# Token-mixing output copies and key-bias adds moved from the Vector engine to the Scalar engine, with new waits and positions in both programs

A Trainium2 kernel in raw Bass, reviewed for correctness before it was run.

## The reference

~~~python
import numpy as np
import jax
import jax.numpy as jnp
def _softmax(x, axis=-1):
    return jax.nn.softmax(x, axis=axis)
def _gelu(x):
    return jax.nn.gelu(x, approximate=True)
def _silu(x):
    return jax.nn.silu(x)
def _sigmoid(x):
    return jax.nn.sigmoid(x)
def _layernorm(x, axis=-1, eps=1e-05):
    m = jnp.mean(x, axis=axis, keepdims=True)
    v = jnp.var(x, axis=axis, keepdims=True)
    return (x - m) / jnp.sqrt(v + eps)
def _scatter_add(tgt, idx, src, axis=0):
    return tgt.at[idx].add(src)
def _segment_sum(src, seg, n):
    return jax.ops.segment_sum(src, seg, n)
kernel_name = 'mk_vit_tower_d1_tok_img1024_r4_d5178e'
def setup_inputs(seed: int=0):
    np.random.seed(seed)
    _w = jnp.asarray
    def _rec_inputs():
        import jax
        import jax.numpy as jnp
        _rk = jax.random.key(seed)
        x = -0.000125008 + 0.999885 * jax.random.normal(jax.random.fold_in(_rk, 1), (4, 512, 256, 4), jnp.float32)
        return x
    x = _rec_inputs()
    def _L0_tok_setup():
        import jax, jax.numpy as jnp
        import numpy as np
        key = jax.random.key(seed)
        k1, k2, k3 = jax.random.split(key, 3)
        B, H, I, O, Dp1 = (4, 512, 256, 256, 4)
        x = jax.random.normal(k1, (B, H, I, Dp1), dtype=jnp.float32)
        weight = 0.1 * jax.random.normal(k2, (O, Dp1), dtype=jnp.float32)
        weighted_sum = 0.1 * jax.random.normal(k3, (O, I), dtype=jnp.float32)
        return {'x': x, 'weight': weight, 'weighted_sum': weighted_sum}
    _L0_tok_all = _L0_tok_setup()
    _L0_tok_in = {k: v for k, v in _L0_tok_all.items() if k in ('weight', 'weighted_sum')}
    del _L0_tok_all
    def _L0_attn_setup():
        import jax, jax.numpy as jnp
        import numpy as np
        DIM = 256
        HEADS = 16
        HEAD_DIM = DIM // HEADS
        K = 13
        NS = K // 2
        SCALE = HEAD_DIM ** (-0.5)
        key = jax.random.key(seed)
        ks = jax.random.split(key, 5)
        B, L = (2, 1024)
        x = jax.random.normal(ks[0], (B, L, DIM), jnp.float32)
        qkv_w = jax.random.normal(ks[1], (3 * DIM, DIM), jnp.float32) * 0.02
        qkv_b = jnp.zeros((3 * DIM,), jnp.float32)
        rpb = jax.random.normal(ks[2], (HEADS, 2 * K - 1), jnp.float32) * 0.02
        proj_w = jax.random.normal(ks[3], (DIM, DIM), jnp.float32) * 0.02
        proj_b = jnp.zeros((DIM,), jnp.float32)
        return dict(x=x, qkv_w=qkv_w, qkv_b=qkv_b, rpb=rpb, proj_w=proj_w, proj_b=proj_b)
    _L0_attn_all = _L0_attn_setup()
    _L0_attn_in = {k: v for k, v in _L0_attn_all.items() if k in ('qkv_w', 'qkv_b', 'rpb', 'proj_w', 'proj_b')}
    del _L0_attn_all
    def _L0_ffn_setup():
        import jax, jax.numpy as jnp
        import numpy as np
        DM = 256
        NEXPERTS = 32
        EXPERTSETS = 4
        EXPERTSIZE = 32
        BATCH, SEQ = (4, 512)
        key = jax.random.key(seed)
        k0, k1, k2, k3 = jax.random.split(key, 4)
        scale = 0.02
        x = jax.random.normal(k0, (BATCH, SEQ, DM), jnp.float32)
        controller = jax.random.normal(k1, (DM, NEXPERTS, EXPERTSETS), jnp.float32) * scale
        f1 = jax.random.normal(k2, (DM, NEXPERTS, EXPERTSETS, EXPERTSIZE), jnp.float32) * scale
        bias = jnp.zeros((NEXPERTS, EXPERTSETS, EXPERTSIZE), jnp.float32)
        f2 = jax.random.normal(k3, (NEXPERTS, EXPERTSETS, EXPERTSIZE, DM), jnp.float32) * scale
        return {'x': x, 'controller': controller, 'f1': f1, 'bias': bias, 'f2': f2}
    _L0_ffn_all = _L0_ffn_setup()
    _L0_ffn_in = {k: v for k, v in _L0_ffn_all.items() if k in ('controller', 'f1', 'bias', 'f2')}
    del _L0_ffn_all
    return {'x': x, 'L0_tok_weight': _L0_tok_in['weight'], 'L0_tok_weighted_sum': _L0_tok_in['weighted_sum'], 'L0_attn_qkv_w': _L0_attn_in['qkv_w'], 'L0_attn_qkv_b': _L0_attn_in['qkv_b'], 'L0_attn_rpb': _L0_attn_in['rpb'], 'L0_attn_proj_w': _L0_attn_in['proj_w'], 'L0_attn_proj_b': _L0_attn_in['proj_b'], 'L0_ffn_controller': _L0_ffn_in['controller'], 'L0_ffn_f1': _L0_ffn_in['f1'], 'L0_ffn_bias': _L0_ffn_in['bias'], 'L0_ffn_f2': _L0_ffn_in['f2']}
def reference(x, L0_tok_weight, L0_tok_weighted_sum, L0_attn_qkv_w, L0_attn_qkv_b, L0_attn_rpb, L0_attn_proj_w, L0_attn_proj_b, L0_ffn_controller, L0_ffn_f1, L0_ffn_bias, L0_ffn_f2):
    import jax
    import jax.numpy as jnp
    def _L0_tok_ref(x, weight, weighted_sum):
        import jax, jax.numpy as jnp
        import numpy as np
        return jnp.einsum('bhid,oi,od->bho', x, weighted_sum, weight)
    def _L0_attn_ref(x, qkv_w, qkv_b, rpb, proj_w, proj_b):
        import jax, jax.numpy as jnp
        import numpy as np
        DIM = 256
        HEADS = 16
        HEAD_DIM = DIM // HEADS
        K = 13
        NS = K // 2
        SCALE = HEAD_DIM ** (-0.5)
        B, L, C = x.shape
        qkv = (x @ qkv_w.T + qkv_b).reshape(B, L, 3, HEADS, HEAD_DIM).transpose(2, 0, 3, 1, 4)
        q, k, v = (qkv[0] * SCALE, qkv[1], qkv[2])
        i = jnp.arange(L)
        ni = jnp.clip(i - NS, 0, L - K)
        pi = NS + jnp.where(i < NS, NS - i, 0) + jnp.where(i + NS >= L, L - i - 1 - NS, 0)
        j = jnp.arange(K)
        nbr = ni[:, None] + j[None, :]
        bidx = pi[:, None] + j[None, :]
        kg = k[:, :, nbr, :]
        vg = v[:, :, nbr, :]
        attn = jnp.einsum('bhld,bhlkd->bhlk', q, kg) + rpb[:, bidx][None]
        attn = jax.nn.softmax(attn, axis=-1)
        out = jnp.einsum('bhlk,bhlkd->bhld', attn, vg)
        out = out.transpose(0, 2, 1, 3).reshape(B, L, C)
        return out @ proj_w.T + proj_b
    def _L0_ffn_ref(x, controller, f1, bias, f2):
        import jax, jax.numpy as jnp
        import numpy as np
        DM = 256
        NEXPERTS = 32
        EXPERTSETS = 4
        EXPERTSIZE = 32
        BATCH, SEQ = (4, 512)
        B, L, d = x.shape
        t = controller.shape[1]
        g = L // t
        grouped = x.reshape(B, g, t, d)
        logits = jnp.einsum('bgtd,des->bgtes', grouped, controller)
        tie = jnp.linspace(0.0, 1e-06, t, dtype=logits.dtype).reshape(t, 1, 1)
        logits = logits + tie
        perm = (logits == jnp.max(logits, axis=-3, keepdims=True)).astype(x.dtype)
        perm = jax.lax.stop_gradient(perm)
        dispatched = jnp.einsum('bgtd,bgtes->bgesd', grouped, perm)
        inner = jax.nn.relu(jnp.einsum('bgesd,desf->bgesf', dispatched, f1) + bias)
        intermediate = jnp.einsum('bgesf,esfd->bgesd', inner, f2)
        out = jnp.einsum('bgesd,bgtes->bgtd', intermediate, perm)
        return out.reshape(B, L, d)
    h = _L0_tok_ref(x, L0_tok_weight, L0_tok_weighted_sum)
    h = h + _L0_attn_ref(_layernorm(h, axis=-1), L0_attn_qkv_w, L0_attn_qkv_b, L0_attn_rpb, L0_attn_proj_w, L0_attn_proj_b)
    h = h + _L0_ffn_ref(_layernorm(h, axis=-1), L0_ffn_controller, L0_ffn_f1, L0_ffn_bias, L0_ffn_f2)
    return h
_drawn_inputs = setup_inputs
def setup_inputs(seed=0):
    import zlib
    import numpy as np
    out = dict(_drawn_inputs(seed))
    spreads = {'L0_attn_qkv_b': (0.0, 0.1), 'L0_attn_proj_b': (0.0, 0.1), 'L0_ffn_bias': (0.0, 0.1)}
    factors = {'L0_attn_rpb': 7.167}
    for name, (base, spread) in spreads.items():
        noise = np.random.default_rng([zlib.crc32(name.encode()), seed]).standard_normal(out[name].shape)
        drawn = base * np.exp(spread * noise) if base else spread * noise
        out[name] = jnp.asarray(drawn.astype(out[name].dtype))
    for name, factor in factors.items():
        out[name] = (out[name] * factor).astype(out[name].dtype)
    return out
~~~

## The kernel before

This version passed the check below.

Parts that the change does not touch are left out, as marked.

~~~python
from contextlib import ExitStack
import numpy as np
import concourse.bass as bass
from concourse import mybir
F32 = mybir.dt.float32
F32R = mybir.dt.float32r
ALU = mybir.AluOpType
ACT = mybir.ActivationFunctionType
AX = mybir.AxisListType
P = 128
BATCH, SEQ, C, TAPS = 4, 512, 256, 4
TILES = SEQ // P
NT = BATCH * TILES
KIN = C * TAPS
HEADS, HD, WIN = 16, 16, 13
RPB = 2 * WIN - 1
BLK = 16
KEYS = 32
NBLK = SEQ // BLK
MASKED = -1.0e38
EPS = 1e-5
GROUP = 32
NG = BATCH * SEQ // GROUP
EXPERTS, FF = 128, 32
ROUND = 8
PREP = (3, 2)
# ... lines 27 to 29 left out
SBUF_FROM, SBUF_TO = 2 * 1024, 229344
# ... lines 31 to 36 left out
def build(nc, x, w_taps, w_sum, qkv_w, qkv_b, rpb, proj_w, proj_b, controller, f1, f_bias, f2, ties, out):
# ... lines 38 to 41 left out
    v_scratch = nc.dram_tensor("v_scratch", [SEQ, C], F32, kind="Internal").ap()
    tab_scratch = nc.dram_tensor("tab_scratch", [3, 2, BLK, 8, KEYS], F32, kind="Internal").ap()
    with ExitStack() as ctx:
        ctx.enter_context(nc.allow_non_contiguous_dma(reason="small weights and windows"))
        def sem(name):
            return ctx.enter_context(nc.semaphore(name))
        bank = [ctx.enter_context(nc.psum_tensor(f"bank{i}", [P, 512], F32)) for i in range(8)]
# ... lines 49 to 163 left out
        def high_in(b):
            return 5 + 6 * b
        def after(base, n):
            return base[0] + n, base[1] + n
        def jobs_in(b):
            return 5 + 8 * b, 4 + 9 * b, 4 + 8 * b, WIDE0 + 2 + 3 * b
        END01, END2, END3, ENDW = 32, 36, 32, WIDE0 + 12
        XN_TURNED = 31 + 2
# ... lines 172 to 176 left out
        def _(sp):
            def load_x(b, waits):
                for t in range(TILES):
                    if waits is not None:
                        sp.wait_ge(copied[1], waits + t + 1)
                    sp.dma_start(x_sb[:, t, :], x_d[4 * b + t, :, :] if isinstance(b, int) else
                                 x_d[bass.ds(4 * b + t, 1), :, :].rearrange("a p n -> (a p) n")).then_inc(x_loaded[t], 16)
            def spread_kv(b, jw, j2, j3, first):
                for i in (6, 7):
                    sp.wait_ge(copied[i], jw + 1)
                for g in range(4):
                    sp.dma_start(k_bd[32 * g:32 * g + 32, :, g, :], kT[32 * g:32 * g + 32, :, :]).then_inc(k_spread, 16)
                sp.wait_ge(copied[3], j3)
                if not first:
                    sp.wait_ge(v_spread, 128 * b)
                sp.dma_start(v_scratch.rearrange("(t p) c -> p t c", p=P), v_sb[:, :, :]).then_inc(v_written, 16)
                sp.wait_ge(v_written, 16 * (b + 1))
                for g in range(4):
                    rows = slice(32 * g, 32 * g + 32)
# ... lines 196 to 212 left out
            sp.dma_start(ctl_sb[:, :, :], controller.rearrange("(k p) e s -> p k (e s)", p=P)).then_inc(ctl_loaded, 16)
            sp.dma_start(qkv_bc[:, :], qkv_b.rearrange("(r p) -> p r", p=P)[:, 0:4]).then_inc(vec_loaded, 16)
            for a in range(2):
                sp.dma_start(v_bias[:, :].rearrange("p (g a c) -> p a g c", g=4, a=2)[:, a, :, :],
# ... lines 217 to 274 left out
        def _(pe):
            def room(i, job):
                if not (isinstance(job, int) and job == 0):
                    pe.wait_ge(copied[i], job)
            def turn4(i, job, sources):
                room(i, job)
                n = 0
                for s in sources:
                    k, m = s.shape[0], int(np.prod(s.shape[1:]))
                    last = nc.tensor.transpose(bank[i][0:m, n:n + k], s, ident[0:k, 0:k])
                    n += k
# ... lines 286 to 305 left out
            def token_products(t, base, j2, j3):
# ... lines 307 to 311 left out
                products(bank[i][:, 0:C], [(xT_high[:, s, k, :], xT_low[:, s, k, :], w_tok_high[:, k, :], w_tok_low[:, k, :])
                                           for k in range(8)]).then_inc(filled[i], 1)
            def turn_xn(b, j01, ready, rows=xn, first=0):
                pe.wait_ge(ready, 4 * (b + 1))
                for i in range(2):
                    turn4(i, PREP[i] + j01, [rows[:, first + t, i * P:(i + 1) * P] for t in range(TILES)])
            def wide(r, j01, jw):
                if r == 2:
                    for i in range(2):
                        pe.wait_ge(copied[i], PREP[i] + j01 + 1)
                room(4 + r, jw)
                products(bank[4 + r][:, :], [(w_qkv_high[:, k, r * P:(r + 1) * P], w_qkv_low[:, k, r * P:(r + 1) * P],
# ... lines 324 to 330 left out
            def scores(b, jw, tiles):
                if 0 in tiles:
                    pe.wait_ge(k_spread, 64 * (b + 1))
                    for i in (4, 5):
                        pe.wait_ge(copied[i], jw)
                for t in tiles:
                    room(4 + t, jw)
                    for n in range(4):
                        for c in range(4):
                            blk, half = 8 * t + 4 * (n // 2) + c, n % 2
                            last = nc.tensor.matmul(bank[4 + t][32 * c:32 * c + 32, n * P:(n + 1) * P],
                                                    q_eo[:, half, blk, :, :].rearrange("p a q -> p (a q)"),
                                                    k_bd[:, half, :, key_base(blk):key_base(blk) + KEYS],
                                                    start=True, stop=True, tile_position=(0, 32 * c))
                    last.then_inc(filled[4 + t], 1)
            def turn_probs(b, t, j01):
                pe.wait_ge(exp_done, 4 * b + t + 1)
                turn4(t % 2, PREP[t % 2] + j01 + t // 2, [score[:, t, n, :] for n in range(4)])
            def values(b, t, j01, jw):
                pe.wait_ge(copied[t % 2], PREP[t % 2] + j01 + t // 2 + 1)
                if t == 0:
                    pe.wait_ge(v_spread, 128 * (b + 1))
                room(4 + t, jw)
                for n in range(4):
                    for c in range(4):
                        blk, half = 8 * t + 4 * (n // 2) + c, n % 2
                        last = nc.tensor.matmul(bank[4 + t][32 * c:32 * c + 32, n * P:(n + 1) * P],
                                                probT[:, t % 2, n, 32 * c:32 * c + 32], v_bd[:, blk, :, half, :],
                                                start=True, stop=True, tile_position=(0, 32 * c))
                last.then_inc(filled[4 + t], 1)
            def turn_att(b, t, j2):
                pe.wait_ge(att_scaled, 4 * b + t + 1)
                turn4(2, j2 + t, [att[:, t, n, :] for n in range(2)])
            def out_proj(t, j2, j3):
# ... lines 365 to 368 left out
                last.then_inc(filled[3], 1)
            def route(b, j01, j2):
                for i in range(2):
                    pe.wait_ge(copied[i], PREP[i] + j01 + 1)
                room(2, j2)
                products(bank[2][:, :], [(ctl_high[:, k, :], ctl_low[:, k, :], xnT_high[:, k, :], xnT_low[:, k, :])
# ... lines 375 to 378 left out
            for i in range(4, 8):
                pe.wait_ge(copied[i], WIDE0)
            token_products(0, X0, 0, 0)
            turn_x(0, 2, X0)
# ... lines 383 to 388 left out
            turn_qkv_weights(2)
            turn4(1, PREP[1] + 3, [proj_sb[:, o, a * P:(a + 1) * P] for a in range(2) for o in range(2)])
            turn4(0, PREP[0] + 3, [f_bias_sb[0:32, :]])
            turn_xn(0, 4, xn_ready)
            for r in (2, 3, 0, 1):
                wide(r, 4, WIDE0)
            for t in range(TILES):
                value_rows(t, 2, 2)
            scores(0, WIDE0 + 1, (0, 1, 2))
            with pe.Fori(0, 3) as b:
                j01, j2, j3, jw = jobs_in(b)
                ja, j2a, j3a = j01 + 4, j2 + 2, j3 + 2
                x_jobs = after(PREP, j01)
                turn_x(b + 1, 0, x_jobs)
                scores(b, jw - 1, (3,))
                turn_x(b + 1, 1, x_jobs)
                token_products(0, x_jobs, j2, j3)
                turn_x(b + 1, 2, x_jobs)
                token_products(1, x_jobs, j2, j3)
                turn_x(b + 1, 3, x_jobs)
                token_products(2, x_jobs, j2, j3)
                turn_probs(b, 0, ja)
                turn_probs(b, 1, ja)
                token_products(3, x_jobs, j2, j3)
                values(b, 0, ja, jw)
                turn_probs(b, 2, ja)
# ... lines 415 to 455 left out
            def dispatch(t):
                pe.wait_ge(copied[t % 2], perm_job(t) + 1)
                pe.wait_ge(cur_ready, t + 1)
                for half in range(2):
                    k = 4 + 2 * (t % 2) + half
                    room(k, ENDW + t // 2)
                    cols = slice(half * P, (half + 1) * P)
                    nc.tensor.matmul(bank[k][:, :], x_cur_high[:, t % 4, cols], perm_bd[:, t % 2, :, :], start=True, stop=False)
                    nc.tensor.matmul(bank[k][:, :], x_cur_low[:, t % 4, cols], perm_bd[:, t % 2, :, :],
                                     start=False, stop=True).then_inc(filled[k], 1)
            turn_perm(0)
            turn_att(3, 3, 31)
# ... lines 468 to 497 left out
            for u in range(ROUND):
# ... lines 499 to 501 left out
                for i in range(4):
                    s, q = 4 * (u % 2) + i, 4 * u + i
                    f2_high = f2_high_a if q < 16 else f2_high_b
                    room(s, MIX0[s] + u // 2)
                    for half in range(2):
                        cols = slice(half * P, (half + 1) * P)
                        last = products(bank[s][:, half * C:(half + 1) * C],
                                        [(f2_high[:, q % 16, cols], f2_low[:, q, cols],
                                          inner_high[:, u % 2, i, :, :], inner_low[:, u % 2, i, :, :])])
                    last.then_inc(filled[s], 1)
            def turn_mixed(t):
                for a in range(2):
                    i = 4 * (t % 2) + a
                    turn4(i, COMB0[i] + t // 2, [interT[:, half, 4 * t + c, :] for c in (2 * a, 2 * a + 1) for half in range(2)])
            for s in range(8):
                pe.wait_ge(copied[s], COMB0[s])
            turn_mixed(0)
            for t in range(NT):
# ... lines 520 to 524 left out
                for c in range(4):
                    last = nc.tensor.matmul(bank[2 + t % 2][32 * c:32 * c + 32, 0:C], permT[:, (4 * t + c) * 32:(4 * t + c + 1) * 32],
                                            mixed[:, t % 2, c, :], start=True, stop=True, tile_position=(0, 32 * c))
                last.then_inc(filled[2 + t % 2], 1)
        def weights_qkv(src, parts, n, put):
# ... lines 530 to 549 left out
        def diagonal(u, j):
            return slice(32 * j, 32 * j + 32), (slice(32 * j, 32 * j + 32), u % 2, slice(None), j, slice(None))
        def take_mixed(eng, copy, u, i):
            s = 4 * (u % 2) + i
            eng.wait_ge(filled[s], MIX0[s] + u // 2 + 1)
            dst = interT[:, :, :, 4 * u + i:EXPERTS:32].rearrange("p a g j -> p a j g")
            src = bank[s].rearrange("p (a j g) -> p a j g", a=2, j=4)
            copy(dst, src).then_inc(copied[s], 1)
        def batch_of(tensor, b):
            return tensor[:, bass.ds(4 * b, 4), :]
        def tile_of(tensor, n):
            return tensor[:, bass.ds(n, 1), :].rearrange("p a c -> p (a c)")
        def flat(ap):
            return ap.rearrange("p a b -> p (a b)")
        @block.scalar
        def _(act):
            def take(i, job, dst, src):
                act.wait_ge(filled[i], job + 1)
                nc.scalar.copy(dst, src).then_inc(copied[i], 1)
            def high(i, job, dst, done=None):
                act.wait_ge(filled[i], job + 1)
                nc.scalar.copy(dst, bank[i][:, :]).then_inc(high_done[i] if done is None else done, 1)
            def take_x(t, base, j2, j3):
                if t >= 2:
                    act.wait_ge(filled[2 + t % 2], (j2, j3)[t % 2] + 1)
                for i in range(2):
                    high(i, base[i] + t, flat(xT_high[:, t % 2, 4 * i:4 * i + 4, :]))
            def exps(b, t):
                act.wait_ge(shifted, 4 * b + t + 1)
                nc.scalar.activation(score[:, t, :, :], score[:, t, :, :], ACT.Exp).then_inc(exp_done, 1)
            def take_xn(j01):
                for i in range(2):
                    high(i, PREP[i] + j01, xnT_high[:, i, :])
            def queries(half, jw):
                act.wait_ge(filled[4 + half], jw + 1)
                for a in range(2):
                    last = nc.scalar.activation(q_eo[:, half, :, a, :], bank[4 + half].rearrange("p (n q) -> p n q", q=BLK), ACT.Identity,
                                                bias=q_bias[:, half, a:a + 1], scale=q_scale[:, a:a + 1])
                last.then_inc(copied[4 + half], 1)
            def probs(t, j01, jw):
                if t >= 2:
                    act.wait_ge(filled[4 + t - 2], jw + 1)
                take(t % 2, PREP[t % 2] + j01 + t // 2, flat(probT[:, t % 2, :, :]), bank[t % 2][:, :])
            def evens(t, jw):
                act.wait_ge(filled[4 + t], jw + 1)
                if t >= 2:
                    act.wait_ge(copied[4 + t - 2], jw + 1)
                nc.scalar.mul(even[:, t % 2, :].rearrange("p (n d) -> p n d", d=HD),
                              bank[4 + t].rearrange("p (n a d) -> p n a d", a=2, d=HD)[:, :, 0, :],
                              parity[:, 0:1]).then_inc(even_done, 1)
            for n in range(4):
                high(4 + n, 0, flat(w_tok_high[:, 2 * n:2 * n + 2, :]), w_high_done)
            for t in range(TILES):
                take_x(t, X0, 0, 0)
            for n in range(3):
                act.wait_ge(filled[n % 2], X0[n % 2] + TILES + n // 2 + 1)
                weights_qkv(bank[n % 2], [w_qkv_high], n, lambda dst, src: nc.scalar.copy(dst[0], src)).then_inc(high_done[n % 2], 1)
            take(1, PREP[1] + 3, flat(w_proj[:, :, :]), bank[1][:, :])
            take(0, PREP[0] + 3, f_biasT[:, :], bank[0][:, 0:32])
            act.wait_ge(ctl_loaded, 16)
            nc.scalar.copy(ctl_high[:, :, :], ctl_sb[:, :, :]).then_inc(ctl_high_done, 1)
            take_xn(4)
            act.wait_ge(q_consts, 3)
            queries(0, WIDE0)
            queries(1, WIDE0)
            with act.Fori(0, 3) as b:
                j01, j2, j3, jw = jobs_in(b)
                ja = j01 + 4
                take_x(0, after(PREP, j01), j2, j3)
                take_x(1, after(PREP, j01), j2, j3)
                exps(b, 0)
                take_x(2, after(PREP, j01), j2, j3)
                exps(b, 1)
                take_x(3, after(PREP, j01), j2, j3)
                exps(b, 2)
                probs(0, ja, jw)
                exps(b, 3)
                probs(1, ja, jw)
                evens(0, jw)
                probs(2, ja, jw)
                evens(1, jw)
                probs(3, ja, jw)
                evens(2, jw)
                evens(3, jw)
                take_xn(ja + 2)
                queries(0, jw + 1)
                queries(1, jw + 1)
                take_xn(ja + 3)
                nc.scalar.copy(batch_of(xn2, b), xn[:, :, :]).then_inc(xn2_kept, 1)
                nc.scalar.copy(batch_of(h, b), h2[:, :, :]).then_inc(h2_kept, 1)
            exps(3, 0)
            exps(3, 1)
            probs(0, 29, ENDW - 1)
            exps(3, 2)
            probs(1, 29, ENDW - 1)
            exps(3, 3)
            evens(0, ENDW - 1)
            probs(2, 29, ENDW - 1)
            evens(1, ENDW - 1)
            probs(3, 29, ENDW - 1)
            evens(2, ENDW - 1)
            evens(3, ENDW - 1)
            def take_dispatched(s, job, groups):
                for half in range(2):
                    k = 4 + 2 * s + half
                    act.wait_ge(filled[k], ENDW + job + 1)
                    nc.scalar.copy(dispT[:, half, :, groups], bank[k].rearrange("p (c e) -> p e c", c=4)).then_inc(copied[k], 1)
            for t in range(3):
                take_dispatched(t % 2, t // 2, slice(4 * t, 4 * t + 4))
            take_xn(XN_TURNED)
            take_dispatched(1, 1, slice(12, 16))
            with act.Fori(2, NT // 2) as i2:
                for s in range(2):
                    take_dispatched(s, i2, bass.ds(8 * i2 + 4 * s, 4))
            def f2_highs(n):
                part = (f2_high_a, f2_high_b)[n // 2]
                nc.scalar.copy(part[:, 8 * (n % 2):8 * (n % 2) + 8, :], f2_sb[:, 8 * n:8 * n + 8, :]).then_inc(f2_high_done, 1)
            def inner_highs(u):
                inner_slot_free(act, u)
                if u % 2 == 0:
                    act.wait_ge(copied[4 + u // 2 % 2], ENDW + 8 + u // 4 + 1)
                for j in range(4):
                    rows, place_j = diagonal(u, j)
                    nc.scalar.activation(inner_high[place_j], innerT[rows, 4 * u:4 * u + 4, :], ACT.Relu).then_inc(inner_high_done, 1)
            act.wait_ge(f2_loaded, 64)
            act.wait_ge(cur_ready, NT)
            f2_highs(0)
            f2_highs(1)
            inner_highs(0)
            inner_highs(1)
            act.wait_ge(filled[4], ENDW + 8 + 1)
            act.wait_ge(filled[5], ENDW + 8 + 1)
            f2_highs(2)
            f2_highs(3)
            for u in range(ROUND):
                take_mixed(act, nc.scalar.copy, u, 0)
                if u + 2 < ROUND:
                    inner_highs(u + 2)
                take_mixed(act, nc.scalar.copy, u, 2)
            with act.Fori(0, NT // 2) as i2:
                for s in range(2):
                    act.wait_ge(filled[2 + s], COMB0[2 + s] + i2)
                    take(4 * s, COMB0[4 * s] + i2, flat(mixed[:, s, 0:2, :]), bank[4 * s][:, :])
        @block.vector
        def _(dve):
            def low(i, n, dst, high_part):
                dve.wait_ge(high_done[i], n + 1)
                nc.vector.tensor_tensor(dst, bank[i][:, :], high_part.bitcast(F32), ALU.subtract).then_inc(copied[i], 1)
            def take_x(t, base):
                for i in range(2):
                    ks = slice(4 * i, 4 * i + 4)
                    low(i, base[i] + t, flat(xT_low[:, t % 2, ks, :]), flat(xT_high[:, t % 2, ks, :]))
            def keep_h(b, t, j2, j3):
                i, j = (2, j2) if t % 2 == 0 else (3, j3)
                if t == 0 and not (isinstance(b, int) and b == 0):
                    dve.wait_ge(h_biased, 4 * b)
                dve.wait_ge(filled[i], j + t // 2 + 1)
                nc.vector.bn_stats(stat[:, t, :], bank[i][:, 0:C]).then_inc(stat_done, 1)
                nc.vector.tensor_copy(h1[:, t, :], bank[i][:, 0:C]).then_inc(copied[i], 1)
            def variance(b, stats, stats_done, m_v, aggregated, v_eps, added):
                dve.wait_ge(stats_done, 4 * (b + 1))
                nc.vector.memset(v_eps[:, :], EPS).then_inc(aggregated, 1)
                for t in range(TILES):
                    nc.vector.bn_aggr(m_v[:, t, :], stats[:, t, :]).then_inc(aggregated, 1)
                dve.wait_ge(aggregated, 5 * (b + 1))
                nc.vector.tensor_tensor(v_eps[:, :], m_v[:, :, 1], v_eps[:, :], ALU.add).then_inc(added, 1)
            def normalise(b, rows, m_v, inv, inv_ready, done, dst):
                dve.wait_ge(inv_ready, b + 1)
                for t in range(TILES):
                    nc.vector.tensor_scalar(dst[:, t, :], rows[:, t, :], m_v[:, t, 0:1], inv[:, t:t + 1],
                                            ALU.subtract, ALU.mult).then_inc(done, 1)
            def first_variance(b, j2, j3):
                dve.wait_ge(copied[2], j2 + 2)
                dve.wait_ge(copied[3], j3 + 2)
                variance(b, stat, stat_done, mean_var, aggr_done, var_eps, eps_added)
            def first_norm(b):
                normalise(b, h1, mean_var, rstd, rstd_ready, xn_ready, xn)
            def take_xn(n):
                for i in range(2):
                    low(i, HIGH0[i] + n, xnT_low[:, i, :], xnT_high[:, i, :])
            def keys(b, half, jw, first):
                if half == 0 and not first:
                    dve.wait_ge(k_spread, 64 * b)
                    dve.wait_ge(v_written, 16 * b)
                dve.wait_ge(filled[6 + half], jw + 1)
                nc.vector.tensor_scalar(kT[:, half, :], bank[6 + half][:, :], qkv_bc[:, 2 + half:3 + half], None,
                                        ALU.add).then_inc(copied[6 + half], 1)
            def value_rows(t, j2, j3):
                i, j = (2, j2) if t % 2 == 0 else (3, j3)
                dve.wait_ge(filled[i], j + t // 2 + 1)
                nc.vector.tensor_tensor(v_sb[:, t, :], bank[i][:, 0:C], v_bias[:, :], ALU.add).then_inc(copied[i], 1)
            def rows_of(t):
                return score[:, t, :, :].rearrange("p n (g r) -> p (n g) r", r=KEYS)
            def row_maxima(b, t, jw):
                dve.wait_ge(filled[4 + t], jw + 1)
                lo = 0 if t == 0 else 2 if t == 3 else 1
                nc.vector.tensor_tensor(flat(score[:, t, :, :]), bank[4 + t][:, :],
                                        flat(bias_tab[:, lo:lo + 2, :]), ALU.add).then_inc(copied[4 + t], 1)
                dve.wait_ge(copied[4 + t], jw + 1)
                nc.vector.tensor_reduce(row_max[:, t, :], rows_of(t), AX.X, ALU.max).then_inc(max_done, 1)
            def row_sums(b, t):
                dve.wait_ge(exp_done, 4 * b + t + 1)
                nc.vector.tensor_reduce(row_sum[:, t, :], rows_of(t), AX.X, ALU.add).then_inc(sum_done, 1)
                dve.wait_ge(sum_done, 4 * b + t + 1)
                nc.vector.reciprocal(row_inv[:, t, :], row_sum[:, t, :]).then_inc(inv_done, 1)
            def odds(b, t):
                dve.wait_ge(even_done, 4 * b + t + 1)
                nc.vector.scalar_tensor_tensor(
                    out=att[:, t, :, :].rearrange("p n (m d) -> p (n m) d", d=HD),
                    in0=bank[4 + t].rearrange("p (n a d) -> p n a d", a=2, d=HD)[:, :, 1, :], scalar=parity[:, 1:2],
                    in1=even[:, t % 2, :].rearrange("p (n d) -> p n d", d=HD), op0=ALU.mult, op1=ALU.add).then_inc(copied[4 + t], 1)
            def turned(t, j2, j3):
                if t >= 2:
# ... lines 763 to 766 left out
            def residual(b, t, j3):
                row = h2[:, t, :] if b is not BATCH - 1 else h[:, 4 * b + t, :]
                dve.wait_ge(filled[3], j3 + t + 1)
                dve.wait_ge(h_biased, 4 * b + t + 1)
                nc.vector.tensor_tensor(row, bank[3][:, 0:C], tile_of(h, 4 * b + t), ALU.add).then_inc(copied[3], 1)
                dve.wait_ge(copied[3], j3 + t + 1)
                nc.vector.bn_stats(stat2[:, t, :], row).then_inc(stat2_done, 1)
            def second_norm(b):
                if b is not BATCH - 1:
                    normalise(b, h2, mean_var2, rstd2, rstd2_ready, xn2_ready, xn)
                else:
                    normalise(b, h[:, NT - TILES:NT, :], mean_var2, rstd2, rstd2_ready, xn2_ready, xn2[:, NT - TILES:NT, :])
            by_group = logit[:, :].rearrange("p (g t) -> p g t", t=GROUP)
            def route_ties(j2):
                dve.wait_ge(filled[2], j2 + 1)
                nc.vector.tensor_tensor(by_group, bank[2].rearrange("p (g t) -> p g t", t=GROUP),
                                        tie[:, :].unsqueeze(1).broadcast_to([P, SEQ // GROUP, GROUP]), ALU.add).then_inc(copied[2], 1)
            def route_max(j2):
                dve.wait_ge(copied[2], j2 + 1)
# ... lines 786 to 790 left out
            nc.vector.memset(tab_fill[:, :], MASKED).then_inc(tab_masked, 1)
            nc.vector.memset(minus_half[:, :], -0.5).then_inc(half_set, 1)
            dve.wait_ge(tok_w_loaded, 32)
            quart = C // 4
            for n in range(4):
                for o in range(2):
                    cols = slice(quart * n, quart * (n + 1))
                    nc.vector.tensor_tensor(w_mix[:, o, cols, :], w_sum_sb[:, o, cols].unsqueeze(2).broadcast_to([P, quart, TAPS]),
                                            w_taps_sb[:, o, :].unsqueeze(1).broadcast_to([P, quart, TAPS]), ALU.mult).then_inc(w_mixed, 1)
            dve.wait_ge(ident_ready, 1)
            nc.vector.tensor_reduce(parity[:, :], ident[:, :].rearrange("p (c a q) -> p a c q", c=4, a=2), AX.XY, ALU.add).then_inc(masks_ready, 1)
            nc.vector.tensor_reduce(quarter[:, :], ident[:, :].rearrange("p (c q) -> p c q", c=4), AX.X, ALU.add).then_inc(masks_ready, 1)
            for n in range(4):
                ks = slice(2 * n, 2 * n + 2)
                dve.wait_ge(w_high_done, n + 1)
                nc.vector.tensor_tensor(flat(w_tok_low[:, ks, :]), bank[4 + n][:, :], flat(w_tok_high[:, ks, :]).bitcast(F32),
                                        ALU.subtract).then_inc(copied[4 + n], 1)
            def qkv_weights(n):
                dve.wait_ge(high_done[n % 2], X0[n % 2] + TILES + n // 2 + 1)
                weights_qkv(bank[n % 2], [w_qkv_low, w_qkv_high], n, lambda dst, src: nc.vector.tensor_tensor(
                    dst[0], src, dst[1].bitcast(F32), ALU.subtract)).then_inc(copied[n % 2], 1)
            for t in range(TILES):
                take_x(t, X0)
                if t:
                    keep_h(0, t - 1, 0, 0)
            qkv_weights(0)
            qkv_weights(1)
            keep_h(0, 3, 0, 0)
            first_variance(0, 0, 0)
            qkv_weights(2)
            dve.wait_ge(ctl_high_done, 1)
            nc.vector.tensor_tensor(ctl_low[:, :, :], ctl_sb[:, :, :], ctl_high[:, :, :].bitcast(F32), ALU.subtract).then_inc(ctl_split, 1)
            dve.wait_ge(masks_ready, 2)
            dve.wait_ge(vec_loaded, 80)
            nc.vector.tensor_scalar(q_scale[:, :], parity[:, :], HD ** -0.5, None, ALU.mult).then_inc(q_consts, 1)
            dve.wait_ge(q_consts, 1)
            for half in range(2):
                nc.vector.tensor_scalar(q_bias[:, half, :], q_scale[:, :], qkv_bc[:, half:half + 1], None, ALU.mult).then_inc(q_consts, 1)
            first_norm(0)
            take_xn(4)
            for half in range(2):
                keys(0, half, WIDE0, True)
            for t in range(TILES):
                value_rows(t, 2, 2)
            dve.wait_ge(tab_spread, 96)
            with dve.Fori(0, 3) as b:
                j01, j2, j3, jw = jobs_in(b)
                n, j2a, j3a = high_in(b), j2 + 2, j3 + 2
                take_x(0, after(HIGH0, n))
                row_maxima(b, 0, jw - 1)
                take_x(1, after(HIGH0, n))
                row_maxima(b, 1, jw - 1)
                keep_h(b + 1, 0, j2, j3)
                take_x(2, after(HIGH0, n))
                row_maxima(b, 2, jw - 1)
                keep_h(b + 1, 1, j2, j3)
                take_x(3, after(HIGH0, n))
                row_maxima(b, 3, jw - 1)
                row_sums(b, 0)
                keep_h(b + 1, 2, j2, j3)
                row_sums(b, 1)
                row_sums(b, 2)
                odds(b, 0)
                keep_h(b + 1, 3, j2, j3)
                first_variance(b + 1, j2, j3)
                row_sums(b, 3)
                odds(b, 1)
                turned(0, j2a, j3a)
                first_norm(b + 1)
                odds(b, 2)
                turned(1, j2a, j3a)
                residual(b, 0, j3a)
                odds(b, 3)
                take_xn(n + 4)
                turned(2, j2a, j3a)
                residual(b, 1, j3a)
                turned(3, j2a, j3a)
                keys(b + 1, 0, jw + 1, False)
                residual(b, 2, j3a)
                keys(b + 1, 1, jw + 1, False)
                residual(b, 3, j3a)
                variance(b, stat2, stat2_done, mean_var2, aggr2_done, var_eps2, eps2_added)
                value_rows(0, j2 + 6, j3 + 6)
                value_rows(1, j2 + 6, j3 + 6)
                second_norm(b)
                value_rows(2, j2 + 6, j3 + 6)
                value_rows(3, j2 + 6, j3 + 6)
                take_xn(n + 5)
                route_ties(j2 + 8)
                route_max(j2 + 8)
                route_pick(b)
            for t in range(TILES):
                row_maxima(3, t, ENDW - 2)
            for t in range(TILES):
                row_sums(3, t)
                if t == 2:
                    odds(3, 0)
            odds(3, 1)
            turned(0, 31, 28)
            odds(3, 2)
            turned(1, 31, 28)
            residual(3, 0, 28)
            odds(3, 3)
            turned(2, 31, 28)
            residual(3, 1, 28)
            turned(3, 31, 28)
            def dispatch_operands(t):
# ... lines 898 to 930 left out
            for rnd in range(4):
# ... lines 932 to 936 left out
                nc.vector.tensor_tensor(innerT[:, qs, :], bank[i].rearrange("p (g n) -> p g n", g=ROUND),
                                        f_biasT[:, qs].unsqueeze(2).broadcast_to([P, ROUND, NG]),
                                        ALU.add).then_inc(copied[i], 1)
                if rnd in (1, 2):
                    inner_lows(rnd - 1)
# ... lines 942 to 951 left out
            def add_experts(s, tile, job, stored):
                k = s % 2
                dve.wait_ge(filled[2 + k], COMB0[2 + k] + job + 1)
                if stored is not None:
                    dve.wait_ge(y_stored[s], stored)
                nc.vector.tensor_tensor(y_sb[:, s, :], bank[2 + k][:, 0:C], tile_of(h, tile), ALU.add).then_inc(copied[2 + k], 1)
            take_turned(0, 0)
            for t in range(4):
                take_turned((t + 1) % 4, (t + 1) // 2)
                add_experts(t, t, t // 2, None)
            with dve.Fori(1, NT // 4 - 1) as i4:
                for s in range(4):
# ... lines 964 to 970 left out
        def _(pool):
# ... lines 972 to 978 left out
            def add_bias(b):
                for t in range(TILES):
                    nc.gpsimd.tensor_tensor(tile_of(h, 4 * b + t), h1[:, t, :], p_bias[:, :], ALU.add).then_inc(h_biased, 1)
            def shift(b, t):
                pool.wait_ge(max_done, 4 * b + t + 1)
# ... lines 984 to 993 left out
            power(0, eps_added, var_eps, rstd, rstd_ready)
            pool.wait_ge(copied[0], PREP[0] + TILES)
            pool.wait_ge(copied[1], PREP[1] + TILES)
            nc.gpsimd.memset(v_bd[:, :, :, :, :], 0.0).then_inc(bd_zeroed, 1)
            pool.wait_ge(vec_loaded, 80)
# ... lines 999 to 1002 left out
            with pool.Fori(0, 3) as b:
                j01, j2, j3, jw = jobs_in(b)
                for t in range(TILES):
                    shift(b, t)
# ... lines 1007 to 1018 left out
            pool.wait_ge(filled[7], ENDW - 1)
            pool.wait_ge(v_written, 16 * BATCH)
            pool.wait_ge(xn2_kept, BATCH - 1)
            high_part(0)
# ... lines 1023 to 1039 left out
_IN = ["x", "L0_tok_weight", "L0_tok_weighted_sum", "L0_attn_qkv_w", "L0_attn_qkv_b", "L0_attn_rpb", "L0_attn_proj_w",
       "L0_attn_proj_b", "L0_ffn_controller", "L0_ffn_f1", "L0_ffn_bias", "L0_ffn_f2"]
def kernel(**inputs):
    import concourse.bacc as bacc
    from concourse.bass_utils import run_bass_kernel_spmd
    nc = bacc.Bacc("TRN2", target_bir_lowering=False, num_devices=1, dynamic_dma_scratch_size=1024)
    arrays, args = {}, []
    arrays["ties"] = np.float32(1e-6) / np.float32(GROUP - 1) * np.arange(GROUP, dtype=np.float32)
    for name in _IN:
        arrays[name] = np.ascontiguousarray(inputs[name])
        args.append(nc.dram_tensor(name, arrays[name].shape, mybir.dt.from_np(arrays[name].dtype), kind="ExternalInput").ap())
    args.append(nc.dram_tensor("ties", (GROUP,), F32, kind="ExternalInput").ap())
    args.append(nc.dram_tensor("out", (BATCH, SEQ, C), F32, kind="ExternalOutput").ap())
# ... lines 1053 to 1056 left out
~~~

## The change

The change takes work off the Vector engine. The PSUM evacuation of the token products into `h1` and the biased evacuation of the keys into `kT` become ScalarE instructions, while VectorE keeps only the `bn_stats` of each token product, now called `h_stats`. The scalar copy waits on `stat_done`, so the two engines never read the bank together, and it is the copy that frees the bank through `copied`. The `v_written` wait that lived in the vector `keys` moves to stand before `value_rows`.

~~~diff
--- before.py
+++ after.py
@@ -579,8 +579,20 @@
                 nc.scalar.activation(score[:, t, :, :], score[:, t, :, :], ACT.Exp).then_inc(exp_done, 1)
             def take_xn(j01):
                 for i in range(2):
                     high(i, PREP[i] + j01, xnT_high[:, i, :])
+            def keep_h(b, t):
+                i = 2 + t % 2
+                if t == 0 and not (isinstance(b, int) and b == 0):
+                    act.wait_ge(h_biased, 4 * b)
+                act.wait_ge(stat_done, 4 * b + t + 1)
+                nc.scalar.copy(h1[:, t, :], bank[i][:, 0:C]).then_inc(copied[i], 1)
+            def keys(b, half, jw, first):
+                if half == 0 and not first:
+                    act.wait_ge(k_spread, 64 * b)
+                act.wait_ge(filled[6 + half], jw + 1)
+                nc.scalar.activation(kT[:, half, :], bank[6 + half][:, :], ACT.Identity,
+                                     bias=qkv_bc[:, 2 + half:3 + half]).then_inc(copied[6 + half], 1)
             def queries(half, jw):
                 act.wait_ge(filled[4 + half], jw + 1)
                 for a in range(2):
                     last = nc.scalar.activation(q_eo[:, half, :, a, :], bank[4 + half].rearrange("p (n q) -> p n q", q=BLK), ACT.Identity,
@@ -600,39 +612,52 @@
             for n in range(4):
                 high(4 + n, 0, flat(w_tok_high[:, 2 * n:2 * n + 2, :]), w_high_done)
             for t in range(TILES):
                 take_x(t, X0, 0, 0)
+                if t:
+                    keep_h(0, t - 1)
             for n in range(3):
+                if n == 2:
+                    keep_h(0, 3)
                 act.wait_ge(filled[n % 2], X0[n % 2] + TILES + n // 2 + 1)
                 weights_qkv(bank[n % 2], [w_qkv_high], n, lambda dst, src: nc.scalar.copy(dst[0], src)).then_inc(high_done[n % 2], 1)
             take(1, PREP[1] + 3, flat(w_proj[:, :, :]), bank[1][:, :])
             take(0, PREP[0] + 3, f_biasT[:, :], bank[0][:, 0:32])
             act.wait_ge(ctl_loaded, 16)
             nc.scalar.copy(ctl_high[:, :, :], ctl_sb[:, :, :]).then_inc(ctl_high_done, 1)
             take_xn(4)
             act.wait_ge(q_consts, 3)
+            keys(0, 0, WIDE0, True)
+            keys(0, 1, WIDE0, True)
             queries(0, WIDE0)
             queries(1, WIDE0)
             with act.Fori(0, 3) as b:
                 j01, j2, j3, jw = jobs_in(b)
                 ja = j01 + 4
-                take_x(0, after(PREP, j01), j2, j3)
-                take_x(1, after(PREP, j01), j2, j3)
+                x_jobs = after(PREP, j01)
+                take_x(0, x_jobs, j2, j3)
+                take_x(1, x_jobs, j2, j3)
                 exps(b, 0)
-                take_x(2, after(PREP, j01), j2, j3)
+                keep_h(b + 1, 0)
+                take_x(2, x_jobs, j2, j3)
                 exps(b, 1)
-                take_x(3, after(PREP, j01), j2, j3)
+                keep_h(b + 1, 1)
+                take_x(3, x_jobs, j2, j3)
                 exps(b, 2)
                 probs(0, ja, jw)
+                keep_h(b + 1, 2)
                 exps(b, 3)
                 probs(1, ja, jw)
+                keep_h(b + 1, 3)
                 evens(0, jw)
                 probs(2, ja, jw)
                 evens(1, jw)
                 probs(3, ja, jw)
                 evens(2, jw)
                 evens(3, jw)
                 take_xn(ja + 2)
+                keys(b + 1, 0, jw + 1, False)
+                keys(b + 1, 1, jw + 1, False)
                 queries(0, jw + 1)
                 queries(1, jw + 1)
                 take_xn(ja + 3)
                 nc.scalar.copy(batch_of(xn2, b), xn[:, :, :]).then_inc(xn2_kept, 1)
@@ -698,15 +723,12 @@
             def take_x(t, base):
                 for i in range(2):
                     ks = slice(4 * i, 4 * i + 4)
                     low(i, base[i] + t, flat(xT_low[:, t % 2, ks, :]), flat(xT_high[:, t % 2, ks, :]))
-            def keep_h(b, t, j2, j3):
+            def h_stats(b, t, j2, j3):
                 i, j = (2, j2) if t % 2 == 0 else (3, j3)
-                if t == 0 and not (isinstance(b, int) and b == 0):
-                    dve.wait_ge(h_biased, 4 * b)
                 dve.wait_ge(filled[i], j + t // 2 + 1)
                 nc.vector.bn_stats(stat[:, t, :], bank[i][:, 0:C]).then_inc(stat_done, 1)
-                nc.vector.tensor_copy(h1[:, t, :], bank[i][:, 0:C]).then_inc(copied[i], 1)
             def variance(b, stats, stats_done, m_v, aggregated, v_eps, added):
                 dve.wait_ge(stats_done, 4 * (b + 1))
                 nc.vector.memset(v_eps[:, :], EPS).then_inc(aggregated, 1)
                 for t in range(TILES):
@@ -726,15 +748,8 @@
                 normalise(b, h1, mean_var, rstd, rstd_ready, xn_ready, xn)
             def take_xn(n):
                 for i in range(2):
                     low(i, HIGH0[i] + n, xnT_low[:, i, :], xnT_high[:, i, :])
-            def keys(b, half, jw, first):
-                if half == 0 and not first:
-                    dve.wait_ge(k_spread, 64 * b)
-                    dve.wait_ge(v_written, 16 * b)
-                dve.wait_ge(filled[6 + half], jw + 1)
-                nc.vector.tensor_scalar(kT[:, half, :], bank[6 + half][:, :], qkv_bc[:, 2 + half:3 + half], None,
-                                        ALU.add).then_inc(copied[6 + half], 1)
             def value_rows(t, j2, j3):
                 i, j = (2, j2) if t % 2 == 0 else (3, j3)
                 dve.wait_ge(filled[i], j + t // 2 + 1)
                 nc.vector.tensor_tensor(v_sb[:, t, :], bank[i][:, 0:C], v_bias[:, :], ALU.add).then_inc(copied[i], 1)
@@ -811,12 +826,12 @@
                     dst[0], src, dst[1].bitcast(F32), ALU.subtract)).then_inc(copied[n % 2], 1)
             for t in range(TILES):
                 take_x(t, X0)
                 if t:
-                    keep_h(0, t - 1, 0, 0)
+                    h_stats(0, t - 1, 0, 0)
             qkv_weights(0)
             qkv_weights(1)
-            keep_h(0, 3, 0, 0)
+            h_stats(0, 3, 0, 0)
             first_variance(0, 0, 0)
             qkv_weights(2)
             dve.wait_ge(ctl_high_done, 1)
             nc.vector.tensor_tensor(ctl_low[:, :, :], ctl_sb[:, :, :], ctl_high[:, :, :].bitcast(F32), ALU.subtract).then_inc(ctl_split, 1)
@@ -827,10 +842,8 @@
             for half in range(2):
                 nc.vector.tensor_scalar(q_bias[:, half, :], q_scale[:, :], qkv_bc[:, half:half + 1], None, ALU.mult).then_inc(q_consts, 1)
             first_norm(0)
             take_xn(4)
-            for half in range(2):
-                keys(0, half, WIDE0, True)
             for t in range(TILES):
                 value_rows(t, 2, 2)
             dve.wait_ge(tab_spread, 96)
             with dve.Fori(0, 3) as b:
@@ -839,20 +852,20 @@
                 take_x(0, after(HIGH0, n))
                 row_maxima(b, 0, jw - 1)
                 take_x(1, after(HIGH0, n))
                 row_maxima(b, 1, jw - 1)
-                keep_h(b + 1, 0, j2, j3)
+                h_stats(b + 1, 0, j2, j3)
                 take_x(2, after(HIGH0, n))
                 row_maxima(b, 2, jw - 1)
-                keep_h(b + 1, 1, j2, j3)
+                h_stats(b + 1, 1, j2, j3)
                 take_x(3, after(HIGH0, n))
                 row_maxima(b, 3, jw - 1)
                 row_sums(b, 0)
-                keep_h(b + 1, 2, j2, j3)
+                h_stats(b + 1, 2, j2, j3)
                 row_sums(b, 1)
                 row_sums(b, 2)
                 odds(b, 0)
-                keep_h(b + 1, 3, j2, j3)
+                h_stats(b + 1, 3, j2, j3)
                 first_variance(b + 1, j2, j3)
                 row_sums(b, 3)
                 odds(b, 1)
                 turned(0, j2a, j3a)
@@ -864,13 +877,12 @@
                 take_xn(n + 4)
                 turned(2, j2a, j3a)
                 residual(b, 1, j3a)
                 turned(3, j2a, j3a)
-                keys(b + 1, 0, jw + 1, False)
                 residual(b, 2, j3a)
-                keys(b + 1, 1, jw + 1, False)
                 residual(b, 3, j3a)
                 variance(b, stat2, stat2_done, mean_var2, aggr2_done, var_eps2, eps2_added)
+                dve.wait_ge(v_written, 16 * (b + 1))
                 value_rows(0, j2 + 6, j3 + 6)
                 value_rows(1, j2 + 6, j3 + 6)
                 second_norm(b)
                 value_rows(2, j2 + 6, j3 + 6)
~~~

## The check

The check is the build for the chip, then a run in the instruction-level simulator with its race detector on. The run must end, and the outputs must be finite and agree with the reference within bounds. The ways it can end:

A. it passes
B. a data race: two accesses to the same memory (SBUF, PSUM or DRAM) that nothing orders, a PSUM bank conflict among them
C. a semaphore race: a wait that different increments can meet, or an increment or clear that is not ordered with a wait and can change what the wait sees
D. deadlock or hang: instructions wait on each other for ever, whether the build finds the cycle, the simulator stops, or the run times out
E. NaN or inf turns up in an output or on the way
F. wrong values: finite, but they differ from the reference by more than the check allows
G. a read of memory that was never written or still holds another tile's data, or an access out of bounds
H. the build refuses the kernel: no space, an operand or instruction that the hardware rules do not allow, or a check of the builder such as low-precision accumulation
I. the chip stops the program with an error

## The review, before the run

**Greatest risk: new ACT-to-DVE waits between two in-order programs.** The scalar `keep_h(b, t)` waits `act.wait_ge(stat_done, 4 * b + t + 1)`, which only DVE's `h_stats` raises. DVE already waits on ACT through `exp_done`, `even_done` and `high_done`. The interleaving of the two programs therefore decides whether they progress.

Prologue:
- ACT runs `take_x(1)`, `keep_h(0, 0)`, `take_x(2)`, `keep_h(0, 1)`, `take_x(3)`, `keep_h(0, 2)`, two weight highs, then `keep_h(0, 3)`.
- DVE runs `h_stats(0, t - 1)` after `take_x(t)`, and `h_stats(0, 3)` after `qkv_weights(1)`.
- Each DVE step needs only ACT highs and, through PE, `keep_h` copies that come earlier in ACT's order, so this part runs through with `stat_done` = 4.

Loop, trip b = 0:
- `keep_h(1, 0)` needs `stat_done` >= 5. DVE's `h_stats(1, 0)` needs `take_x(0)` and `take_x(1)`, both earlier on ACT. Safe.
- `keep_h(1, 1)` needs 6. DVE first needs `take_x(2)`, which is earlier. Safe.
- `keep_h(1, 2)` needs 7. DVE first needs `take_x(3)` and `row_sums(0, 0)`, hence `exps(0, 0)`. All are earlier. Safe.
- `keep_h(1, 3)` needs 8. DVE's order is `row_sums(b, 1)`, `row_sums(b, 2)`, `odds(b, 0)`, `h_stats(b + 1, 3, j2, j3)`. `odds(0, 0)` opens with `dve.wait_ge(even_done, 4 * b + t + 1)`, so it needs `even_done` >= 1. The only visible producer is `evens(0, jw)` on ACT. ACT's order is `probs(1, ja, jw)`, `keep_h(b + 1, 3)`, `evens(0, jw)`.

The last case is a cycle. ACT holds at `stat_done` >= 8 with the value at 7. DVE holds at `even_done` >= 1 with the value at 0. Each awaited increment lies behind the other engine's blocked wait.

The Trainium skill's PSUM page describes the ScalarE and VectorE queues as strict FIFO, so neither engine can step past its wait. PE cannot help: `token_products(3)` and `values(0, 0)` can both finish, and `filled[3]` and `filled[4]` are not what is missing. Before the change the copy sat on DVE after `odds(b, 0)`, and ACT waited for nothing there. Placing `keep_h(b + 1, 3)` after `evens(0, jw)` would break the cycle.

**Other suspicions, checked:**
- `h1` write after read: `keep_h(b + 1, 0)` waits `h_biased` >= 4(b+1) for Pool's `add_bias`. `stat_done` comes from a DVE instruction after `first_norm(b)`. Ordered.
- `h1` read after write: `first_variance` waits `copied[2]` >= j2 + 2 and `copied[3]` >= j3 + 2, which now covers ACT's copies. `eps_added` follows it, so a Pool read behind `power` inherits the order.
- Banks 2 and 3: ACT reads only after `bn_stats` completes, and PE refills only after `copied`. There is no collision.
- `copied[2]` and `copied[3]` now have increments from two engines. PE's `room` wait stands between ACT's token jobs and DVE's `turned`, `residual` and `value_rows` jobs, so no wait can be met by the wrong increment.
- Counts: bank 2 still gets 2 + 4 + 2 + 1 = 9 per trip and bank 3 gets 2 + 4 + 2 = 8, matching `jobs_in`.
- `kT`: ACT waits `k_spread` >= 64(b+1) before overwriting, and SP waits `copied[6]` and `copied[7]`. In the prologue `q_consts` >= 3 carries DVE's `vec_loaded` wait to `qkv_bc`.
- `v_sb`: the moved `dve.wait_ge(v_written, 16 * (b + 1))` has the old threshold, since `keys` was called with b + 1.
- Operands: Identity with a [P, 1] bias is already used by `queries`. Numerics are a plain fp32 copy and add.

Least trusted place: `keep_h(b + 1, 3)` standing before `evens(0, jw)` on ACT.

Chances: A 2%, B 2%, C 1%, D 92%, E 0.5%, F 1%, G 0.5%, H 0.5%, I 0.5%.

Forecast: D.

## The result

The version deadlocked.

~~~text
DeadlockException: Deadlock detected!
simulate(): machine quiescent with 7 timeline(s) still parked — deadlock:
  core 0 I-2472: parked on SemWait { wait: SyncWait { sync_type: semaphore, id: 140, ant_name: Some("stat_done"), wait_mode: sem_ge_reg, wait_value: None, wait_reg: Some("Activation_tmp_2469") }, receive_overhead_ns: 8 }
  core 0 I-256: parked on SemWait { wait: SyncWait { sync_type: semaphore, id: 114, ant_name: Some("copied6"), wait_mode: sem_ge_reg, wait_value: None, wait_reg: Some("SP_tmp_253") }, receive_overhead_ns: 0 }
  core 0 I-2928: parked on SemWait { wait: SyncWait { sync_type: semaphore, id: 154, ant_name: Some("even_done"), wait_mode: sem_ge_reg, wait_value: None, wait_reg: Some("DVE_tmp_2905") }, receive_overhead_ns: 7 }
  core 0 I-2930: parked on DeviceAcquire { device: Engine { engine: DVE, component: WAIT_STAGE }, role: OTHER, parts: DeviceParts { mask: 65535, mode: 0 } }
  core 0 I-3584: parked on SemWait { wait: SyncWait { sync_type: semaphore, id: 112, ant_name: Some("copied4"), wait_mode: sem_ge_reg, wait_value: None, wait_reg: Some("Pool_tmp_3581") }, receive_overhead_ns: 8 }
  core 0 I-3739: parked on DeviceAcquire { device: Engine { engine: Activation, component: WAIT_STAGE }, role: OTHER, parts: DeviceParts { mask: 65535, mode: 0 } }
  core 0 I-964: parked on SemWait { wait: SyncWait { sync_type: semaphore, id: 155, ant_name: Some("att_scaled"), wait_mode: sem_ge_reg, wait_value: None, wait_reg: Some("PE_tmp_854") }, receive_overhead_ns: 12 }
  Core 0: DVE waits for ACT, ACT waits for DVE.
  The program has branches, so an instruction said to be still to come may never run.
  Core 0: DVE is stuck at I-2928 (TensorScalarPtr, kernel.py:772): even_done (Sem154) is 0 and must be >= 1. ACT I-2478 (Activation, kernel.py:609) would add 1, but comes 2 instructions after I-2472, where ACT is stuck; 7 more instructions would add to it.
  Core 0: ACT is stuck at I-2472 (TensorCopy, kernel.py:588): stat_done (Sem140) is 7 and must be >= 8. DVE I-2876 (BNStats, kernel.py:730) adds 1 on each pass of its loop, and DVE is stuck in that loop at I-2928; 3 more instructions would add to it.
  Core 0: PL is stuck at I-3584 (EventSemaphore, just before kernel.py:1003): copied4 (Sem112) is 3 and must be >= 4. ACT I-2512 (Activation, kernel.py:598) would add 1, but comes 20 instructions after I-2472, where ACT is stuck; 14 more instructions would add to it.
[cut]
~~~

## The repair

A later version passed the same check. Against the failing version:

~~~diff
--- before.py
+++ after.py
@@ -857,20 +857,20 @@
                 take_x(2, after(HIGH0, n))
                 row_maxima(b, 2, jw - 1)
                 h_stats(b + 1, 1, j2, j3)
                 take_x(3, after(HIGH0, n))
                 row_maxima(b, 3, jw - 1)
                 row_sums(b, 0)
                 h_stats(b + 1, 2, j2, j3)
                 row_sums(b, 1)
                 row_sums(b, 2)
+                h_stats(b + 1, 3, j2, j3)
                 odds(b, 0)
-                h_stats(b + 1, 3, j2, j3)
                 first_variance(b + 1, j2, j3)
                 row_sums(b, 3)
                 odds(b, 1)
                 turned(0, j2a, j3a)
                 first_norm(b + 1)
                 odds(b, 2)
                 turned(1, j2a, j3a)
                 residual(b, 0, j3a)
                 odds(b, 3)
~~~

## Why

**Code order in one loop trip.** These are the lines that matter in the failing version.

- ACT runs `probs(1, ja, jw)`, then `keep_h(b + 1, 3)`, then `evens(0, jw)`.
- DVE runs `row_sums(b, 2)`, then `odds(b, 0)`, then `h_stats(b + 1, 3, j2, j3)`.

On ACT, the producer of `even_done` stands after `keep_h(b + 1, 3)`. On DVE, the trip's fourth producer of `stat_done` stands after `odds(b, 0)`.

**The two waits.**
- `keep_h` opens its copy with `act.wait_ge(stat_done, 4 * b + t + 1)`. Called with b + 1 = 1 and t = 3, it needs 8.
- `odds` opens with `dve.wait_ge(even_done, 4 * b + t + 1)`. Called with b = 0 and t = 0, it needs 1.

**The counts.**
- The prologue's four `h_stats(0, …)` calls bring `stat_done` to 4.
- In the first trip `h_stats(1, 0)`, `h_stats(1, 1)` and `h_stats(1, 2)` bring it to 7, and all three precede `odds(0, 0)`.
- The eighth increment lies behind `odds(0, 0)`.
- No `evens` has run yet, so `even_done` is 0, and its first increment lies behind `keep_h(1, 3)`.

ACT therefore waits for DVE and DVE waits for ACT. The tool gives the same numbers: "stat_done (Sem140) is 7 and must be >= 8" and "even_done (Sem154) is 0 and must be >= 1".

**Why the earlier version ran.** The copy into `h1` was on DVE, directly after its `bn_stats`, and visible ACT code did not wait on `stat_done`. ACT reached `evens(0, jw)` with no tie to the fourth `bn_stats`. The change added that tie and placed it ahead of `evens(0, jw)`, while DVE kept its old order around `odds(b, 0)`.

**The other parked engines.**
- SP waits on `copied6`. The visible wait on it, in `spread_kv`, is for the keys, whose increment now comes from ACT's `keys`, after the blocked copy.
- Pool needs `copied4` at 4. By the visible code, the value 3 comes from the `w_tok_low` subtraction, the first `queries(0, WIDE0)` and `row_maxima(0, 0)`. Next in that order is `odds(0, 0)` on DVE. The tool names a later ACT instruction as one that would add. Either producer is behind the cycle.
- PE waits on `att_scaled`, whose producer is in a part left out, so its link is not shown. The tool's named cycle has only ACT and DVE in it.

**The repair.** It moves one call: `h_stats(b + 1, 3, j2, j3)` now stands before `odds(b, 0)`. Once past `row_sums(b, 2)`, DVE then needs only `filled[3]` from `token_products(3, x_jobs, j2, j3)` to raise `stat_done` to 8. On PE that product follows `turn_probs(b, 1, ja)` and precedes `values(b, 0, ja, jw)`. Its visible needs are met by DVE's `take_x` lows, which stand before the moved call, and by ACT steps before `keep_h(b + 1, 3)`: the `take_x` highs, `exps(b, 1)`, and `keep_h(b + 1, 1)`, which frees bank 3.

ACT can then copy, run `evens(0, jw)`, and release `odds(b, 0)`. Both waits and their thresholds stay, so this removes the cycle and does not silence the check. The repaired version passed.

The repair touches nothing else. The moved `keys`, the new place of the `v_written` wait and the `x_jobs` name are unchanged between the failing and passing versions, so none of them is the fault.

Moving `keep_h(b + 1, 3)` after `evens(0, jw)` on ACT should also break the cycle (not run). The evidence does not say which of the two orders is faster.

## On a chip

It would hang there too: the wait thresholds and program order are in the code, the Trainium skill's PSUM page says the ScalarE and VectorE queues are strict FIFO, and its page "Debugging Trainium Hangs" lists unsatisfiable semaphore waits as a cause of kernel hangs. No chip run is shown.

## The review in hindsight

The review was right, in both letter and place. The deciding step was to take the loop trip's four new `stat_done` waits one by one and, for each, list what stands before the matching `h_stats` on DVE. The first three closed. The fourth gave "`odds(0, 0)` opens with `dve.wait_ge(even_done, 4 * b + t + 1)`, so it needs `even_done` >= 1", with `evens(0, jw)` behind the waiting copy on ACT.

Its values, 7 against 8 and 0 against 1, are those of the tool. It also closed the escape through PE by naming `token_products(3)` and `values(0, 0)` as able to finish.

Its suggested cure moves the ACT copy later, whereas the repair moves the DVE statistic earlier. The suggestion was not run, but nothing shown speaks against it. The review did not trace the waits after the cycle, such as Pool's on `copied4`; these did not affect the forecast.

## What to carry to other kernels

When work moves from one in-order engine to another and gains a wait on the first, list for each new wait everything that stands before its producer on the first engine. If any of those steps waits on the engine that holds the new wait, the increment it needs must stand before the new wait. Check every unrolled call separately: here three of the four calls in a trip were safe, and only the fourth stood on the wrong side of `odds` and `evens`.
